# A change to a kernel

A Trainium2 kernel in Tile for eight cores. Each change is traced through the code before it is run; then its result is given, and at the end why.

## The inputs

From the reference program:

~~~python
kernel_name = 'mk_conv_seq_d1_conv_nhwc256_r2_3cfb64'
_drawn_inputs = setup_float32
def setup_float32(seed: int=0):
    np.random.seed(seed)
    _w = jnp.asarray
    def _rec_inputs():
        import jax
        import jax.numpy as jnp
        _gk = jax.random.key(0)
        x = -0.0003929 + 0.9999 * jax.random.normal(jax.random.fold_in(_gk, 1), (16, 32, 32, 128), jnp.float32)
        return x
    x = _rec_inputs()
    def _L0_conv_setup():
        import math
        import jax, jax.numpy as jnp
        import numpy as np
        B, H, W, C = (16, 32, 32, 128)
        _POS = [(-1, -1), (-1, 0), (-1, 1), (0, -1), (0, 0), (0, 1), (1, -1), (1, 0), (1, 1)]
        def _local_attn(hn, w_qkv, b_qkv):
            Bb, Hh, Ww, Cc = hn.shape
            qkv = jnp.einsum('bhwc,dc->bhwd', hn, w_qkv) + b_qkv
            q, k, v = jnp.split(qkv, 3, axis=-1)
            kp = jnp.pad(k, ((0, 0), (1, 1), (1, 1), (0, 0)))
            vp = jnp.pad(v, ((0, 0), (1, 1), (1, 1), (0, 0)))
            scale = 1.0 / math.sqrt(Cc)
            scores = jnp.stack([(q * kp[:, 1 + dy:1 + dy + Hh, 1 + dx:1 + dx + Ww, :]).sum(-1) for dy, dx in _POS], axis=-1) * scale
            w = jax.nn.softmax(scores, axis=-1)
            out = jnp.zeros_like(v)
            for i, (dy, dx) in enumerate(_POS):
                out = out + w[..., i:i + 1] * vp[:, 1 + dy:1 + dy + Hh, 1 + dx:1 + dx + Ww, :]
            return out
        key = jax.random.key(0)
        ks = jax.random.split(key, 6)
        return {'h': jax.random.normal(ks[0], (B, H, W, C), jnp.float32), 'w_perc': jax.random.normal(ks[1], (3 * C, 1, 3, 3), jnp.float32) * 0.1, 'b_perc': jnp.zeros((3 * C,), jnp.float32), 'w_up1': jax.random.normal(ks[2], (2 * C, 3 * C, 1, 1), jnp.float32) * 0.02, 'b_up1': jnp.zeros((2 * C,), jnp.float32), 'w_up2': jax.random.normal(ks[3], (C, 2 * C, 1, 1), jnp.float32) * 0.02, 'b_up2': jnp.zeros((C,), jnp.float32), 'w_qkv': jax.random.normal(ks[4], (3 * C, C), jnp.float32) * 0.02, 'b_qkv': jnp.zeros((3 * C,), jnp.float32)}
    _L0_conv_all = _L0_conv_setup()
    _L0_conv_in = {k: v for k, v in _L0_conv_all.items() if k in ('w_perc', 'b_perc', 'w_up1', 'b_up1', 'w_up2', 'b_up2', 'w_qkv', 'b_qkv')}
    del _L0_conv_all
    return {'x': x, 'L0_conv_w_perc': _L0_conv_in['w_perc'], 'L0_conv_b_perc': _L0_conv_in['b_perc'], 'L0_conv_w_up1': _L0_conv_in['w_up1'], 'L0_conv_b_up1': _L0_conv_in['b_up1'], 'L0_conv_w_up2': _L0_conv_in['w_up2'], 'L0_conv_b_up2': _L0_conv_in['b_up2'], 'L0_conv_w_qkv': _L0_conv_in['w_qkv'], 'L0_conv_b_qkv': _L0_conv_in['b_qkv']}
def setup_float32(seed=0):
    import zlib
    import numpy as np
    out = dict(_drawn_inputs(seed))
    spreads = {'L0_conv_b_perc': (0.0, 0.8),
     'L0_conv_b_up1': (0.0, 0.524),
     'L0_conv_b_up2': (0.0, 0.1),
     'L0_conv_b_qkv': (0.0, 0.1)}
    factors = {'L0_conv_w_perc': 3.011, 'L0_conv_w_up1': 2.804}
    for name, (base, spread) in spreads.items():
        noise = np.random.default_rng([zlib.crc32(name.encode()), seed]).standard_normal(out[name].shape)
        drawn = base * np.exp(spread * noise) if base else spread * noise
        out[name] = jnp.asarray(drawn.astype(out[name].dtype))
    for name, factor in factors.items():
        out[name] = (out[name] * factor).astype(out[name].dtype)
    return out
def setup_inputs():
    return {k: jnp.asarray(v).astype(jnp.bfloat16) for k, v in setup_float32(0).items()}
~~~

## The kernel

This version passes the check below.

~~~python
import math
import numpy as np
import concourse.tile as tile
from concourse import bass, mybir
from concourse.libnrt import ArmIdentity, get_fabric
BF = mybir.dt.bfloat16
F32 = mybir.dt.float32
AF = mybir.ActivationFunctionType
ALU = mybir.AluOpType
AX = mybir.AxisListType
ET = mybir.EngineType
C = 128
KR, KC = 6, 18
NK = KR * KC
SCALE = 1.0 / math.sqrt(C)
NEG = -30000.0
def input_shard_spec():
    return {"x": (("core_a", "core_b", "hbm"), None, None, None)}
def _consts():
    import ml_dtypes
    ident = np.eye(128, dtype=np.float32)
    mask = np.full((128, 2, KR, KC), NEG, np.float32)
    for p in range(128):
        lr, c = (p // 16) % 4, p % 16
        mask[p, :, lr : lr + 3, c : c + 3] = 0.0
    valid = np.zeros((128, 3, 2, 2), np.float32)
    for v in range(3):
        for k in range(2):
            for h in range(2):
                ok = np.ones((KR, KC), np.float32)
                if v == 0 and h == 0:
                    ok[0] = 0
                if v == 2 and h == 1:
                    ok[KR - 1] = 0
                if k == 0:
                    ok[:, 0] = 0
                if k == 1:
                    ok[:, KC - 1] = 0
                valid[:NK, v, k, h] = ok.reshape(-1)
    pad = np.zeros((128, 3, 2, NK), np.float32)
    for v in range(3):
        for k in range(2):
            for p in range(128):
                pad[p, v, k] = 1.0 - valid[:NK, v, k, p // 64]
    t = np.concatenate([ident, mask.reshape(128, -1), valid.reshape(128, -1), pad.reshape(128, -1)], axis=1)
    return t.astype(ml_dtypes.bfloat16)
def kernel(tc: tile.TileContext, ins: dict, outs: list) -> None:
    nc = tc.nc
    x, out = ins["x"], outs[0]
    NB = 8
    land = nc.dram_tensor("land", [8, NB, 256, C], BF, kind="Internal")
    cst_d = nc.inline_tensor(_consts())
    node = {}
    for a in range(128):
        arm = ArmIdentity(a, n=128)
        node[arm.logical] = arm
    def mask_of(src, dst):
        return get_fabric().get_dma_mask(src.pa.rid, int(src.pa.se_id), dst.pa.rid, int(dst.pa.se_id))
    with (
        tc.sbuf_pool(name="sb", bufs=1) as sb,
        tc.sbuf_pool(name="wk", bufs=2) as wk,
        tc.psum_pool(name="pcv", bufs=3) as pcv,
        tc.psum_pool(name="pa", bufs=5) as pa,
    ):
        mine = sb.tile([128, NB, 2, C], BF, name="mine")
        idt = sb.tile([128, 128], BF, name="idt")
        cst = sb.tile([128, 8 * NK + 12], BF, name="cst")
        xs = sb.tile([128, 2, 2, 4, C], BF, name="xs")
        w1 = sb.tile([128, 2, 384], BF, name="w1")
        w2 = sb.tile([128, 256], BF, name="w2")
        wq = sb.tile([128, 3, C], BF, name="wq")
        wp = sb.tile([128, 27], BF, name="wp")
        bp = sb.tile([128, 3], BF, name="bp")
        bcb = sb.tile([128, 5], BF, name="bcb")
        bvb = sb.tile([128, C], BF, name="bvb")
        xd = x.rearrange("i h w c -> i (h w) c").rearrange("i (h p s) c -> p i h s c", h=2, s=4)
        nc.sync.dma_start(out=w1[:], in_=ins["L0_conv_w_up1"].rearrange("(h d) p a b -> d h (p a b)", h=2))
        nc.scalar.dma_start(out=idt[:], in_=cst_d[:, 0:128])
        nc.sync.dma_start(out=wp[:], in_=ins["L0_conv_w_perc"].rearrange("(c j) o a b -> c (j o a b)", j=3))
        nc.sync.dma_start(out=xs[:, 0], in_=xd[:, 0])
        nc.sync.dma_start(out=bvb[:], in_=ins["L0_conv_b_qkv"][256:384].partition_broadcast(128))
        nc.gpsimd.dma_start(out=w2[:], in_=ins["L0_conv_w_up2"].rearrange("c d a b -> c (d a b)"))
        nc.sync.dma_start(out=wq[:], in_=ins["L0_conv_w_qkv"].rearrange("(t d) c -> d t c", t=3))
        nc.sync.dma_start(out=bcb[:, 0:2], in_=ins["L0_conv_b_up1"].rearrange("(h d) -> d h", h=2))
        nc.sync.dma_start(out=bp[:], in_=ins["L0_conv_b_perc"].rearrange("(c j) -> c j", j=3))
        nc.sync.dma_start(out=bcb[:, 2:3], in_=ins["L0_conv_b_up2"].rearrange("(h d) -> d h", h=1))
        nc.sync.dma_start(out=bcb[:, 3:5], in_=ins["L0_conv_b_qkv"][0:256].rearrange("(h d) -> d h", h=2))
        nc.sync.dma_start(out=xs[:, 1], in_=xd[:, 1])
        nc.sync.dma_start(out=cst[:], in_=cst_d[:, 128:])
        warm = sb.tile([128, 512], BF, name="warm")
        nc.vector.memset(warm[:], 0.0)
        wact = sb.tile([128, 1], F32, name="wact")
        nc.scalar.activation(wact[:], warm[:, 0:1], AF.Gelu)
        ident = idt[:]
        mask2 = cst[:, 0 : 2 * NK]
        valid = cst[:, 2 * NK : 12 + 2 * NK]
        padind = cst[:, 12 + 2 * NK :].rearrange("p (v k) -> p v k", v=3)
        xp = [sb.tile([128, 34, 34], BF, name=f"xp{i}") for i in range(2)]
        hp = [sb.tile([128, 34, 34], BF, name=f"hp{i}") for i in range(2)]
        qz = [sb.tile([128, 4, 768], BF, name=f"qz{i}") for i in range(2)]
        etz = [sb.tile([NK, 768], BF, name=f"etz{i}") for i in range(3)]
        hz = sb.tile([128, 2, 2, 2, 128], BF, name="hz")
        for i in range(2):
            for t in (xp[i], hp[i]):
                nc.gpsimd.memset(t[:, 0:34:33, :], 0.0)
                nc.gpsimd.memset(t[:, 1:33, 0:34:33], 0.0)
        vb = sb.tile([128, 12, 128], BF, name="vb")
        wm = pa.tile([128, 512], F32, name="wm", tag="ps")
        def warmup(k):
            for _ in range(k):
                nc.tensor.matmul(wm[:], lhsT=warm[:, 0:128], rhs=warm[:], start=True, stop=True, skip_group_check=True)
        w1t = sb.tile([128, 3, 256], BF, name="w1t")
        wpf = sb.tile([128, 3, 9], F32, name="wpf")
        def xtrans(i):
            for f in range(2):
                p = pa.tile([128, 4, 128], BF, name="xt_p", tag="ps")
                for s in range(4):
                    nc.tensor.transpose(p[:, s], xs[:, i, f, s], ident)
                dst = xp[i][:, 1 + 16 * f : 17 + 16 * f, 1:33].rearrange("c r (q s) -> c r q s", s=4)
                src = p.rearrange("c s (r q) -> c r q s", q=8)
                if f == 0 or i == 0:
                    nc.scalar.copy(out=dst, in_=src)
                else:
                    nc.vector.tensor_copy(dst, src)
        weff = sb.tile([128, 9, 256], BF, name="weff")
        prs = {}
        PT = (2, 4, 6, 8)
        def pact(t):
            pr = prs[t] = wk.tile([128, 3, 256], BF, name="pr", tag="pr", bufs=9)
            for j in range(2 if t in PT else 1):
                nc.scalar.activation(pr[:, j], w1t[:, j], AF.Copy, scale=wpf[:, j, t : t + 1])
            if t in PT:
                nc.gpsimd.tensor_tensor(pr[:, 1], pr[:, 0], pr[:, 1], ALU.add)
        def pdve(t):
            pr = prs[t]
            for j in range(2 if t in PT else 1, 3):
                nc.vector.tensor_scalar(pr[:, j], w1t[:, j], wpf[:, j, t : t + 1], None, ALU.mult)
            if t not in PT:
                nc.vector.tensor_tensor(pr[:, 1], pr[:, 1], pr[:, 2], ALU.add)
        def pfin(t):
            pr = prs[t]
            if t in PT:
                nc.vector.tensor_tensor(weff[:, t], pr[:, 2], pr[:, 1], ALU.add)
            else:
                nc.vector.tensor_tensor(weff[:, t], pr[:, 0], pr[:, 1], ALU.add)
        wt = sb.tile([128, 4, 128], BF, name="wt")
        bcol = sb.tile([128, 5], F32, name="bcol")
        beff = sb.tile([128, 2], F32, name="beff")
        sml = sb.tile([128, 3], F32, name="sml")
        bgs = sb.tile([128, 1], F32, name="bgs")
        bqrep = sb.tile([128, 128], BF, name="bqrep")
        wrep = sb.tile([128, 18], BF, name="wrep")
        maskv = sb.tile([128, 3, 2 * NK], BF, name="maskv")
        with tc.manual_schedule(engines={ET.PE, ET.Activation, ET.DVE, ET.Pool}):
            warmup(5)
            w1p = [pa.tile([128, 256], BF, name=f"w1p{j}", tag="ps") for j in range(3)]
            for j in range(3):
                for h in range(2):
                    nc.tensor.transpose(w1p[j][:, h * 128 : h * 128 + 128], w1[:, h, j:384:3], ident)
            nc.vector.tensor_copy(wpf[:], wp.rearrange("c (j t) -> c j t", j=3))
            nc.scalar.copy(out=w1t[:, 0], in_=w1p[0][:])
            nc.vector.tensor_copy(w1t[:, 1], w1p[1][:])
            nc.scalar.copy(out=w1t[:, 2], in_=w1p[2][:])
            pact(0)
            nc.gpsimd.tensor_copy(bqrep[:], bcb[:, 3:4].broadcast_to([128, 128]))
            pdve(0)
            pfin(0)
            xtrans(0)
            wt_p = pa.tile([128, 3, 128], BF, name="wt_p", tag="ps")
            for h in range(2):
                nc.tensor.transpose(wt_p[:, h], w2[:, h * 128 : h * 128 + 128], ident)
            nc.tensor.transpose(wt_p[:, 2], wq[:, 2], ident)
            a_p = pa.tile([128, 128], F32, name="a_p", tag="ps")
            nc.tensor.matmul(a_p[:], lhsT=wq[:, 0], rhs=wq[:, 1], start=True, stop=True)
            for ts in ((1, 2), (3, 4), (5, 6), (7, 8)):
                for t in ts:
                    pact(t)
                for t in ts:
                    pdve(t)
                pfin(ts[0])
                if ts[0] > 1:
                    pfin(ts[0] - 1)
            pfin(8)
            xtrans(1)
            zk = "p n (b x) -> p (n b) x"
            for i in range(2):
                nc.gpsimd.memset(qz[i].rearrange(zk, x=384)[:, :, 64:192], 0.0)
                if i == 0:
                    nc.gpsimd.tensor_tensor(vb[:], bvb[:, None, :].broadcast_to([128, 12, 128]),
                                            valid[:, :, None].broadcast_to([128, 12, 128]), ALU.mult)
                    for t in etz:
                        nc.gpsimd.memset(t.rearrange("p (b x) -> p b x", x=384)[:, :, 64:192], 0.0)
                    nc.gpsimd.memset(hz[:], 0.0)
        def conv_mm(ps, i, n, t, h, first, last):
            dy, dx = t // 3, t % 3
            r0 = 8 * n + dy
            nc.tensor.matmul(ps[:, h], lhsT=weff[:, t, h * 128 : h * 128 + 128],
                             rhs=xp[i][:, r0 : r0 + 8, dx : dx + 32],
                             start=first, stop=last, skip_group_check=True)
        sm_p = pa.tile([128, 8], F32, name="sm_p", tag="ps")
        def small():
            for h in range(2):
                for j in range(3):
                    nc.tensor.matmul(sm_p[:, h : h + 1], lhsT=w1t[:, j, h * 128 : h * 128 + 128],
                                     rhs=bp[:, j : j + 1], start=(j == 0), stop=(j == 2), skip_group_check=True)
            for j, (l, r) in enumerate(((wq[:, 1], bcb[:, 3:4]), (wq[:, 0], bcb[:, 4:5]), (bqrep[:], bcb[:, 4:5]))):
                nc.tensor.matmul(sm_p[:, 2 + j : 3 + j], lhsT=l, rhs=r, start=True, stop=True, skip_group_check=True)
        def conv_paced(i, ns):
            pss = [pcv.tile([128, 2, 256], F32, name="cv", tag="cv") for _ in ns]
            for t in (0, 1, 3, 2, 5, 4, 7, 6, 8):
                if t == 5:
                    small()
                for h in range(2):
                    for j, n in enumerate(ns):
                        conv_mm(pss[j], i, n, t, h, t == 0 and h == 0, t == 8)
            return pss
        backlog = []
        cps = {}
        def conv_gen(c):
            i, n = c // 4, c % 4
            ps = pcv.tile([128, 2, 256], F32, name="cv", tag="cv")
            cps[c] = ps
            for h in range(2):
                for t in range(9):
                    conv_mm(ps, i, n, t, h, t == 0, t == 8)
                    yield
        def conv_all():
            for c in range(3, 8):
                yield from conv_gen(c)
        work = conv_all()
        done = [0]
        def F(k):
            for _ in range(k):
                if next(work, 1) is None:
                    done[0] += 1
        hid, hbs, vs, es, ens, ets, ups, ss = {}, {}, {}, {}, {}, {}, {}, {}
        def FU(c):
            F(18 * (c - 2) - done[0])
        def G(c):
            FU(c)
            hd = wk.tile([128, 2, 256], BF, name="hid", tag="hid", bufs=4)
            for h in range(2):
                nc.scalar.activation(hd[:, h], cps[c][:, h], AF.Gelu, bias=beff[:, h : h + 1])
            hid[c] = hd
        def UA(c):
            i, n = c // 4, c % 4
            p = pa.tile([128, 256], F32, name="up_p", tag="ps")
            for h in range(2):
                nc.tensor.matmul(p[:], lhsT=wt[:, h], rhs=hid[c][:, h], start=(h == 0), stop=(h == 1))
            rows = slice(1 + 8 * n, 9 + 8 * n)
            nc.vector.scalar_tensor_tensor(
                hp[i][:, rows, 1:33], p.rearrange("c (r w) -> c r w", w=32), bcol[:, 2:3], xp[i][:, rows, 1:33],
                ALU.add, ALU.add)
            hb = wk.tile([128, 2, 8, 16], BF, name="hb", tag="hb", bufs=4)
            nc.gpsimd.tensor_copy(hb[:], hp[i][:, rows, 1:33].rearrange("c r (k w) -> c k r w", k=2))
            if n in (0, 3):
                e = n // 3
                nc.gpsimd.tensor_copy(
                    hz[:, i, e, :, 64 * e : 64 * e + 64].rearrange("c k (r w) -> c k r w", w=16),
                    hp[i][:, 1 + 8 * n + 4 * e : 5 + 8 * n + 4 * e, 1:33].rearrange("c r (k w) -> c k r w", k=2))
            hbs[c] = hb
        def UB(c):
            i, n = c // 4, c % 4
            rows = slice(1 + 8 * n, 9 + 8 * n)
            g = pa.tile([128, 256], F32, name="g_p", tag="ps")
            nc.tensor.matmul(g[:], lhsT=wt[:, 3], rhs=hp[i][:, rows, 1:33].rearrange("c r (k w) -> c k r w", k=2), start=True,
                             stop=True)
            nc.scalar.activation(qz[i][:, n].rearrange("c (b x) -> c b x", x=192)[:, :, 0:64],
                                 g.rearrange("c (b x) -> c b x", x=64), AF.Identity, bias=bgs[:], scale=SCALE)
        def SM(c):
            i, n = c // 4, c % 4
            s = pa.tile([128, 2, NK], F32, name="s_p", tag="ps")
            for k in range(2):
                for h in range(2):
                    r0, c0 = 8 * n + 4 * h, 16 * k
                    b0 = 384 * k + 128 * h
                    nc.tensor.matmul(s[:, k], lhsT=qz[i][:, n, b0 : b0 + 128],
                                     rhs=hp[i][:, r0 : r0 + KR, c0 : c0 + KC], start=(k == 0 and h == 0), stop=False,
                                     skip_group_check=True)
            sk = s.rearrange("q k (r w) -> q k r w", w=KC)
            var = 0 if n == 0 else (2 if n == 3 else 1)
            for k in range(2):
                nc.tensor.matmul(sk[:, k, :, k * (KC - 1)], lhsT=hbs[c][:, k].rearrange("c a b -> c (a b)"),
                                 rhs=wrep[:, 0:KR], start=False, stop=False, skip_group_check=True)
                if var != 1:
                    nc.tensor.matmul(sk[:, k, 0 if var == 0 else KR - 1, 1 - k : KC - k], lhsT=hz[:, i, var // 2, k],
                                     rhs=wrep[:, 0 : KC - 1], start=False, stop=False, skip_group_check=True)
            nc.tensor.matmul(s[:], lhsT=ident, rhs=maskv[:, var], start=False, stop=True, skip_group_check=True)
            nm = wk.tile([128, 2], F32, name="nm", tag="nm", bufs=4)
            nc.vector.tensor_reduce(nm[:], s[:], AX.X, ALU.max, negate=True)
            ss[c] = (s, nm)
        def VV(c):
            i, n = c // 4, c % 4
            hw = wk.tile([128, 4, KR, KC], BF, name="hw", tag="hw", bufs=3)
            for k in range(2):
                for h in range(2):
                    r0, c0 = 8 * n + 4 * h, 16 * k
                    nc.gpsimd.tensor_copy(hw[:, 2 * k + h], hp[i][:, r0 : r0 + KR, c0 : c0 + KC])
            vp = pa.tile([NK, 4, 128], F32, name="v_p", tag="ps")
            for w in range(4):
                nc.tensor.matmul(vp[:, w], lhsT=hw[:, w].rearrange("c a b -> c (a b)"), rhs=wt[:, 2],
                                 start=True, stop=True, skip_group_check=True)
            v = wk.tile([NK, 4, 128], BF, name="v", tag="v", bufs=4)
            var = 0 if n == 0 else (2 if n == 3 else 1)
            nc.vector.tensor_tensor(v[:], vp[:], vb[0:NK, 4 * var : 4 * var + 4], ALU.add)
            vs[c] = v
        def EX(c):
            s, nm = ss[c]
            e = wk.tile([128, 2, NK], BF, name="e", tag="e", bufs=3)
            d = wk.tile([128, 2], F32, name="d", tag="d", bufs=3)
            for k in range(2):
                nc.scalar.activation(e[:, k], s[:, k], AF.Exp, bias=nm[:, k : k + 1], accum_out=d[:, k : k + 1])
            rd = wk.tile([128, 2], F32, name="rd", tag="rd", bufs=3)
            nc.vector.reciprocal(rd[:], d[:])
            en = wk.tile([128, 2, NK], BF, name="en", tag="en", bufs=3)
            for k in range(2):
                nc.vector.tensor_scalar(en[:, k], e[:, k], rd[:, k : k + 1], None, ALU.mult)
            ens[c] = en
        def TT(c):
            etp = pa.tile([NK, 2, 128], BF, name="et_p", tag="ps")
            for k in range(2):
                nc.tensor.transpose(etp[:, k], ens[c][:, k], ident)
            et = etz[c % 3]
            nc.scalar.copy(out=et.rearrange("p (b x) -> p b x", x=192)[:, :, 0:64],
                           in_=etp.rearrange("p k (h x) -> p (k h) x", x=64))
            ets[c] = et
        def OO(c):
            o = pa.tile([128, 2, 128], F32, name="o_p", tag="ps")
            for k in range(2):
                for h in range(2):
                    b0 = 384 * k + 128 * h
                    nc.tensor.matmul(o[:, k], lhsT=ets[c][:, b0 : b0 + 128], rhs=vs[c][:, 2 * k + h],
                                     start=(k == 0 and h == 0), stop=False, skip_group_check=True)
            for k in range(2):
                nc.tensor.matmul(o[:, k], lhsT=hbs[c][:, k].rearrange("c a b -> c (a b)"), rhs=ident,
                                 start=False, stop=True, skip_group_check=True)
            nc.vector.tensor_copy(mine[:, c], o[:])
            send(c)
            store(c)
        l5 = land.rearrange("rk m (r k q) c -> rk m r q k c", r=8, k=2, q=16)
        od = out.rearrange("(rk i) (br r) k c -> rk (i br) (r k c)", rk=8, r=8)
        ld = land.rearrange("rk m p c -> rk m (p c)")
        with tc.collective(replica_groups=[list(range(8))], shared_outs=[land[:]], sems=NB) as cc:
            def send(m):
                for arm in tc.SwitchCoreId([ET.Pool], n=128):
                    r = arm.logical % 8
                    dst = node[arm.logical - r]
                    cc.remote_dma(l5[r, m], mine[:, m], remote_sem=cc.sems[m], pid=dst.pa.pnc,
                                  routing_id=dst.pa.rid, dma_engine_mask=mask_of(arm, dst))
                    if r == 0:
                        tot = sum(bin(mask_of(node[arm.logical + q], dst)).count("1") for q in range(8))
                        cc.wait_inc(cc.sems[m], tot, acquire=[land[:, m]])
            def store(m):
                for arm in tc.SwitchCoreId([ET.SP], n=128):
                    if arm.logical % 8 == 0:
                        nc.sync.dma_start(out=od[:, m].rearrange("a (b c) -> a b c", b=16),
                                          in_=ld[:, m].rearrange("a (b c) -> a b c", b=16))
            with tc.manual_schedule(engines={ET.Activation}):
                for c, ps in enumerate(conv_paced(0, [0, 1, 2])):
                    cps[c] = ps
                nc.scalar.copy(out=wt[:, 0:3], in_=wt_p[:])
                nc.vector.tensor_copy(wt[:, 3], a_p[:])
                nc.vector.tensor_copy(bcol[:], bcb[:])
                nc.vector.tensor_tensor(beff[:], sm_p[:, 0:2], bcol[:, 0:2], ALU.add)
                nc.vector.tensor_scalar(sml[:], sm_p[:, 2:5], -SCALE, None, ALU.mult)
                nc.vector.tensor_scalar(bgs[:], sml[:, 0:1], -1.0, None, ALU.mult)
                nc.vector.tensor_copy(wrep[:], sml[:, 1:2].broadcast_to([128, 18]))
                for v in range(3):
                    nc.vector.scalar_tensor_tensor(maskv[:, v], padind[:, v], sml[:, 2:3], mask2, ALU.mult, ALU.add)
                G(0); G(1); UA(0); G(2); UA(1); UB(0); UB(1); G(3); UA(2); UB(2); UA(3); UB(3)
                SM(0); EX(0); VV(0); SM(1); EX(1); VV(1); TT(0); SM(2); EX(2); VV(2); TT(1); OO(0)
                G(4); TT(2); OO(1); UA(4); SM(3); VV(3); G(5); OO(2); UB(4); UA(5); UB(5); SM(4); VV(4)
                EX(3); EX(4); TT(3); TT(4); OO(3); OO(4)
                G(6); UA(6); UB(6); G(7); SM(5); VV(5)
                EX(5); UA(7); UB(7); SM(6); TT(5); VV(6); EX(6); OO(5); SM(7); VV(7); TT(6); EX(7); OO(6); TT(7); OO(7)
~~~

## The check

Each version is built for the chip and then run in the instruction-level simulator with its race detector on. The run must end, and the outputs must be finite and agree with the reference within bounds. A version can fail by a data race, a semaphore race, a deadlock, NaN or inf, wrong values, a read of memory that it has not written, or a refusal by the build. The simulator fills memory that was never written with NaN and refuses most reads of bytes that still belong to an earlier tile. Tile gives a tile its slot at its first write; tiles of one tag take their slots in the order in which the code first writes them, while other ready work may be reordered; a deadlock over slots is found when the kernel is built. The race detector takes semaphore waits and drains, with what follows from them, as order. Queue order serves between TensorE's matmuls and transposes, except in the row-tile case below; on another engine it does not order a compute instruction's write after an earlier compute instruction's read, whatever the distance. It also counts as data races, when nothing orders them, two engines on one PSUM bank and 32-partition quadrant, reads included; two matmuls from different row tiles of one tiling mode into one bank and quadrant; and two Pool instructions in which different Q7 cores both read or both write the same 16 partitions, the cores being counted from each operand's start partition. A wait on an engine's compute instruction covers its earlier compute instructions. Most reads of SBUF or PSUM bytes last written under another tensor's name are refused, padding included.

## Change 1, to the kernel above

~~~diff
--- before.py
+++ after.py
@@ -14,6 +14,17 @@
 NK = KR * KC
 SCALE = 1.0 / math.sqrt(C)
 NEG = -30000.0
+ORDER = (
+    "GE0 GE2 CV30 CV31 UP0 GE1 UP2 H0 CV32 CV33 H2 CV34 CV35 HW1 UP1 GM0 CV36 H1 GQ0a CV40 HB2 CV41 HB0 "
+    "CV37 CV38 HB1 CV42 GE3 HW0 CV43 VM1 GM1 CV44 VE1 GQ1a CV45 CV46 GM2 SM1 SM0 MX1 CV50 EX1 MX0 CV60 "
+    "VM0 UP3 GQ2a EN1 CV51 EX0 CV47 H3 CV61 CV52 HW3 TM1 CV48 ET1v SM2 VE0 CV53 HW2 GM3 GE4 CV54 CV55 HB3 "
+    "VM3 GQ3a CV56 VE3 CV62 SM3 MX2 CV63 EN0 CV70 EX2 CV64 MX3 CV65 UP4 EX3 CV66 H4 CV71 CV57 EN3 HB4 "
+    "CV67 CV58 EN2 OM1 CV72 GE5 OE1v CV73 GM4 TM3 SD1 CV74 GQ4a UP5 ET3a CV68 H5 TM0 VM2 GE6 ET0v HB5 GM5 "
+    "VE2 SM4 HW4 UP6 GQ5v CV75 H6 OM3 MX4 HW5 SM5 OE3v EX4 OM0 MX5 TM2 HB6 VM4 OE0v EX5 SD3 CV76 ET2v "
+    "CV77 EN4 CV78 GM6 EN5 VM5 TM4 OM2 VE5 GE7 OE2v TM5 SD2 ET5a UP7 ET4a OM5 GQ6a H7 SD0 OE5v GM7 SM6 "
+    "HW6 VE4 GQ7a MX6 HB7 VM6 OM4 SD5 SM7 EX6 HW7 MX7 OE4a EN6 EX7 SD4 VE6 TM6 VM7 ET6a EN7 OM6 VE7 TM7 "
+    "OE6a ET7a SD6 OM7 OE7v SD7 "
+)
 def input_shard_spec():
     return {"x": (("core_a", "core_b", "hbm"), None, None, None)}
 def _consts():
@@ -42,7 +53,7 @@
         for k in range(2):
             for p in range(128):
                 pad[p, v, k] = 1.0 - valid[:NK, v, k, p // 64]
-    t = np.concatenate([ident, mask.reshape(128, -1), valid.reshape(128, -1), pad.reshape(128, -1)], axis=1)
+    t = np.concatenate([ident, valid.reshape(128, -1), mask.reshape(128, -1), pad.reshape(128, -1)], axis=1)
     return t.astype(ml_dtypes.bfloat16)
 def kernel(tc: tile.TileContext, ins: dict, outs: list) -> None:
     nc = tc.nc
@@ -63,8 +74,8 @@
         tc.psum_pool(name="pa", bufs=5) as pa,
     ):
         mine = sb.tile([128, NB, 2, C], BF, name="mine")
-        idt = sb.tile([128, 128], BF, name="idt")
-        cst = sb.tile([128, 8 * NK + 12], BF, name="cst")
+        idt = sb.tile([128, 140], BF, name="idt")
+        cst = sb.tile([128, 8 * NK], BF, name="cst")
         xs = sb.tile([128, 2, 2, 4, C], BF, name="xs")
         w1 = sb.tile([128, 2, 384], BF, name="w1")
         w2 = sb.tile([128, 256], BF, name="w2")
@@ -75,7 +86,7 @@
         bvb = sb.tile([128, C], BF, name="bvb")
         xd = x.rearrange("i h w c -> i (h w) c").rearrange("i (h p s) c -> p i h s c", h=2, s=4)
         nc.sync.dma_start(out=w1[:], in_=ins["L0_conv_w_up1"].rearrange("(h d) p a b -> d h (p a b)", h=2))
-        nc.scalar.dma_start(out=idt[:], in_=cst_d[:, 0:128])
+        nc.scalar.dma_start(out=idt[:], in_=cst_d[:, 0:140])
         nc.sync.dma_start(out=wp[:], in_=ins["L0_conv_w_perc"].rearrange("(c j) o a b -> c (j o a b)", j=3))
         nc.sync.dma_start(out=xs[:, 0], in_=xd[:, 0])
         nc.sync.dma_start(out=bvb[:], in_=ins["L0_conv_b_qkv"][256:384].partition_broadcast(128))
@@ -86,24 +97,25 @@
         nc.sync.dma_start(out=bcb[:, 2:3], in_=ins["L0_conv_b_up2"].rearrange("(h d) -> d h", h=1))
         nc.sync.dma_start(out=bcb[:, 3:5], in_=ins["L0_conv_b_qkv"][0:256].rearrange("(h d) -> d h", h=2))
         nc.sync.dma_start(out=xs[:, 1], in_=xd[:, 1])
-        nc.sync.dma_start(out=cst[:], in_=cst_d[:, 128:])
+        nc.sync.dma_start(out=cst[:], in_=cst_d[:, 140:])
         warm = sb.tile([128, 512], BF, name="warm")
         nc.vector.memset(warm[:], 0.0)
         wact = sb.tile([128, 1], F32, name="wact")
         nc.scalar.activation(wact[:], warm[:, 0:1], AF.Gelu)
-        ident = idt[:]
+        ident = idt[:, 0:128]
+        valid = idt[:, 128:140]
         mask2 = cst[:, 0 : 2 * NK]
-        valid = cst[:, 2 * NK : 12 + 2 * NK]
-        padind = cst[:, 12 + 2 * NK :].rearrange("p (v k) -> p v k", v=3)
+        padind = cst[:, 2 * NK :].rearrange("p (v k) -> p v k", v=3)
         xp = [sb.tile([128, 34, 34], BF, name=f"xp{i}") for i in range(2)]
         hp = [sb.tile([128, 34, 34], BF, name=f"hp{i}") for i in range(2)]
         qz = [sb.tile([128, 4, 768], BF, name=f"qz{i}") for i in range(2)]
         etz = [sb.tile([NK, 768], BF, name=f"etz{i}") for i in range(3)]
         hz = sb.tile([128, 2, 2, 2, 128], BF, name="hz")
-        for i in range(2):
-            for t in (xp[i], hp[i]):
-                nc.gpsimd.memset(t[:, 0:34:33, :], 0.0)
-                nc.gpsimd.memset(t[:, 1:33, 0:34:33], 0.0)
+        def pads(t):
+            nc.gpsimd.memset(t[:, 0:34:33, :], 0.0)
+            nc.gpsimd.memset(t[:, 1:33, 0:34:33], 0.0)
+        def zeroq(i):
+            nc.gpsimd.memset(qz[i].rearrange("p n (b x) -> p (n b) x", x=384)[:, :, 64:192], 0.0)
         vb = sb.tile([128, 12, 128], BF, name="vb")
         wm = pa.tile([128, 512], F32, name="wm", tag="ps")
         def warmup(k):
@@ -151,6 +163,32 @@
         bqrep = sb.tile([128, 128], BF, name="bqrep")
         wrep = sb.tile([128, 18], BF, name="wrep")
         maskv = sb.tile([128, 3, 2 * NK], BF, name="maskv")
+        def conv_mm(ps, i, n, t, h, first, last):
+            dy, dx = t // 3, t % 3
+            r0 = 8 * n + dy
+            nc.tensor.matmul(ps[:, h], lhsT=weff[:, t, h * 128 : h * 128 + 128],
+                             rhs=xp[i][:, r0 : r0 + 8, dx : dx + 32],
+                             start=first, stop=last, skip_group_check=True)
+        cps = {}
+        sm_l = []
+        def small():
+            sm_p = pa.tile([128, 8], F32, name="sm_p", tag="ps")
+            sm_l.append(sm_p)
+            for h in range(2):
+                for j in range(3):
+                    nc.tensor.matmul(sm_p[:, h : h + 1], lhsT=w1t[:, j, h * 128 : h * 128 + 128],
+                                     rhs=bp[:, j : j + 1], start=(j == 0), stop=(j == 2), skip_group_check=True)
+            for j, (l, r) in enumerate(((wq[:, 1], bcb[:, 3:4]), (wq[:, 0], bcb[:, 4:5]), (bqrep[:], bcb[:, 4:5]))):
+                nc.tensor.matmul(sm_p[:, 2 + j : 3 + j], lhsT=l, rhs=r, start=True, stop=True, skip_group_check=True)
+        def conv_paced():
+            for c in range(3):
+                cps[c] = pcv.tile([128, 2, 256], F32, name="cv", tag="cv")
+            for t in (0, 1, 3, 2, 5, 4, 7, 6, 8):
+                if t == 6:
+                    small()
+                for h in range(2):
+                    for c in range(3):
+                        conv_mm(cps[c], 0, c, t, h, t == 0 and h == 0, t == 8)
         with tc.manual_schedule(engines={ET.PE, ET.Activation, ET.DVE, ET.Pool}):
             warmup(5)
             w1p = [pa.tile([128, 256], BF, name=f"w1p{j}", tag="ps") for j in range(3)]
@@ -162,6 +200,10 @@
             nc.vector.tensor_copy(w1t[:, 1], w1p[1][:])
             nc.scalar.copy(out=w1t[:, 2], in_=w1p[2][:])
             pact(0)
+            pads(xp[0])
+            zeroq(0)
+            nc.gpsimd.tensor_tensor(vb[:], bvb[:, None, :].broadcast_to([128, 12, 128]),
+                                    valid[:, :, None].broadcast_to([128, 12, 128]), ALU.mult)
             nc.gpsimd.tensor_copy(bqrep[:], bcb[:, 3:4].broadcast_to([128, 128]))
             pdve(0)
             pfin(0)
@@ -172,9 +214,13 @@
             nc.tensor.transpose(wt_p[:, 2], wq[:, 2], ident)
             a_p = pa.tile([128, 128], F32, name="a_p", tag="ps")
             nc.tensor.matmul(a_p[:], lhsT=wq[:, 0], rhs=wq[:, 1], start=True, stop=True)
+            extra = [lambda: pads(xp[1]), lambda: pads(hp[0]),
+                     lambda: [nc.gpsimd.memset(t.rearrange("p (b x) -> p b x", x=384)[:, :, 64:192], 0.0) for t in etz],
+                     lambda: (nc.gpsimd.memset(hz[:], 0.0), pads(hp[1]), zeroq(1))]
             for ts in ((1, 2), (3, 4), (5, 6), (7, 8)):
                 for t in ts:
                     pact(t)
+                extra.pop(0)()
                 for t in ts:
                     pdve(t)
                 pfin(ts[0])
@@ -182,103 +228,77 @@
                     pfin(ts[0] - 1)
             pfin(8)
             xtrans(1)
-            zk = "p n (b x) -> p (n b) x"
-            for i in range(2):
-                nc.gpsimd.memset(qz[i].rearrange(zk, x=384)[:, :, 64:192], 0.0)
-                if i == 0:
-                    nc.gpsimd.tensor_tensor(vb[:], bvb[:, None, :].broadcast_to([128, 12, 128]),
-                                            valid[:, :, None].broadcast_to([128, 12, 128]), ALU.mult)
-                    for t in etz:
-                        nc.gpsimd.memset(t.rearrange("p (b x) -> p b x", x=384)[:, :, 64:192], 0.0)
-                    nc.gpsimd.memset(hz[:], 0.0)
-        def conv_mm(ps, i, n, t, h, first, last):
-            dy, dx = t // 3, t % 3
-            r0 = 8 * n + dy
-            nc.tensor.matmul(ps[:, h], lhsT=weff[:, t, h * 128 : h * 128 + 128],
-                             rhs=xp[i][:, r0 : r0 + 8, dx : dx + 32],
-                             start=first, stop=last, skip_group_check=True)
-        sm_p = pa.tile([128, 8], F32, name="sm_p", tag="ps")
-        def small():
-            for h in range(2):
-                for j in range(3):
-                    nc.tensor.matmul(sm_p[:, h : h + 1], lhsT=w1t[:, j, h * 128 : h * 128 + 128],
-                                     rhs=bp[:, j : j + 1], start=(j == 0), stop=(j == 2), skip_group_check=True)
-            for j, (l, r) in enumerate(((wq[:, 1], bcb[:, 3:4]), (wq[:, 0], bcb[:, 4:5]), (bqrep[:], bcb[:, 4:5]))):
-                nc.tensor.matmul(sm_p[:, 2 + j : 3 + j], lhsT=l, rhs=r, start=True, stop=True, skip_group_check=True)
-        def conv_paced(i, ns):
-            pss = [pcv.tile([128, 2, 256], F32, name="cv", tag="cv") for _ in ns]
-            for t in (0, 1, 3, 2, 5, 4, 7, 6, 8):
-                if t == 5:
-                    small()
-                for h in range(2):
-                    for j, n in enumerate(ns):
-                        conv_mm(pss[j], i, n, t, h, t == 0 and h == 0, t == 8)
-            return pss
-        backlog = []
-        cps = {}
-        def conv_gen(c):
-            i, n = c // 4, c % 4
-            ps = pcv.tile([128, 2, 256], F32, name="cv", tag="cv")
-            cps[c] = ps
-            for h in range(2):
-                for t in range(9):
-                    conv_mm(ps, i, n, t, h, t == 0, t == 8)
-                    yield
-        def conv_all():
-            for c in range(3, 8):
-                yield from conv_gen(c)
-        work = conv_all()
-        done = [0]
-        def F(k):
-            for _ in range(k):
-                if next(work, 1) is None:
-                    done[0] += 1
-        hid, hbs, vs, es, ens, ets, ups, ss = {}, {}, {}, {}, {}, {}, {}, {}
-        def FU(c):
-            F(18 * (c - 2) - done[0])
-        def G(c):
-            FU(c)
-            hd = wk.tile([128, 2, 256], BF, name="hid", tag="hid", bufs=4)
-            for h in range(2):
-                nc.scalar.activation(hd[:, h], cps[c][:, h], AF.Gelu, bias=beff[:, h : h + 1])
-            hid[c] = hd
-        def UA(c):
-            i, n = c // 4, c % 4
-            p = pa.tile([128, 256], F32, name="up_p", tag="ps")
-            for h in range(2):
-                nc.tensor.matmul(p[:], lhsT=wt[:, h], rhs=hid[c][:, h], start=(h == 0), stop=(h == 1))
-            rows = slice(1 + 8 * n, 9 + 8 * n)
+            conv_paced()
+            nc.scalar.copy(out=wt[:, 0:3], in_=wt_p[:])
+            nc.vector.tensor_copy(wt[:, 3], a_p[:])
+            nc.vector.tensor_copy(bcol[:], bcb[:])
+            nc.vector.tensor_tensor(beff[:], sm_l[0][:, 0:2], bcol[:, 0:2], ALU.add)
+            nc.vector.tensor_scalar(sml[:], sm_l[0][:, 2:5], -SCALE, None, ALU.mult)
+            nc.vector.tensor_scalar(bgs[:], sml[:, 0:1], -1.0, None, ALU.mult)
+            nc.vector.tensor_copy(wrep[:], sml[:, 1:2].broadcast_to([128, 18]))
+            for v in range(3):
+                nc.vector.scalar_tensor_tensor(maskv[:, v], padind[:, v], sml[:, 2:3], mask2, ALU.mult, ALU.add)
+        hid, hbs, vs, ens, ets, up, gp, sp, vp, tp, op, ex, hws = [{} for _ in range(13)]
+        def loc(c):
+            n = c % 4
+            return c // 4, n, slice(1 + 8 * n, 9 + 8 * n), 0 if n == 0 else (2 if n == 3 else 1)
+        def CV(c, k):
+            if k == 0:
+                cps[c] = pcv.tile([128, 2, 256], F32, name="cv", tag="cv")
+            for q in (2 * k, 2 * k + 1):
+                conv_mm(cps[c], c // 4, c % 4, q % 9, q // 9, q % 9 == 0, q % 9 == 8)
+        def GE(c):
+            hid[c] = wk.tile([128, 2, 256], BF, name="hid", tag="hid", bufs=6)
+            for h in range(2):
+                nc.scalar.activation(hid[c][:, h], cps[c][:, h], AF.Gelu, bias=beff[:, h : h + 1])
+        def UP(c):
+            up[c] = pa.tile([128, 256], F32, name="up_p", tag="ps")
+            for h in range(2):
+                nc.tensor.matmul(up[c][:], lhsT=wt[:, h], rhs=hid[c][:, h], start=(h == 0), stop=(h == 1))
+        def H(c):
+            i, n, rows, var = loc(c)
             nc.vector.scalar_tensor_tensor(
-                hp[i][:, rows, 1:33], p.rearrange("c (r w) -> c r w", w=32), bcol[:, 2:3], xp[i][:, rows, 1:33],
+                hp[i][:, rows, 1:33], up[c].rearrange("c (r w) -> c r w", w=32), bcol[:, 2:3], xp[i][:, rows, 1:33],
                 ALU.add, ALU.add)
-            hb = wk.tile([128, 2, 8, 16], BF, name="hb", tag="hb", bufs=4)
-            nc.gpsimd.tensor_copy(hb[:], hp[i][:, rows, 1:33].rearrange("c r (k w) -> c k r w", k=2))
+        def HB(c):
+            i, n, rows, var = loc(c)
+            hbs[c] = wk.tile([128, 2, 8, 16], BF, name="hb", tag="hb", bufs=8)
+            nc.gpsimd.tensor_copy(hbs[c][:], hp[i][:, rows, 1:33].rearrange("c r (k w) -> c k r w", k=2))
             if n in (0, 3):
                 e = n // 3
                 nc.gpsimd.tensor_copy(
                     hz[:, i, e, :, 64 * e : 64 * e + 64].rearrange("c k (r w) -> c k r w", w=16),
                     hp[i][:, 1 + 8 * n + 4 * e : 5 + 8 * n + 4 * e, 1:33].rearrange("c r (k w) -> c k r w", k=2))
-            hbs[c] = hb
-        def UB(c):
-            i, n = c // 4, c % 4
-            rows = slice(1 + 8 * n, 9 + 8 * n)
-            g = pa.tile([128, 256], F32, name="g_p", tag="ps")
-            nc.tensor.matmul(g[:], lhsT=wt[:, 3], rhs=hp[i][:, rows, 1:33].rearrange("c r (k w) -> c k r w", k=2), start=True,
-                             stop=True)
-            nc.scalar.activation(qz[i][:, n].rearrange("c (b x) -> c b x", x=192)[:, :, 0:64],
-                                 g.rearrange("c (b x) -> c b x", x=64), AF.Identity, bias=bgs[:], scale=SCALE)
+        def GM(c):
+            i, n, rows, var = loc(c)
+            gp[c] = pa.tile([128, 256], F32, name="g_p", tag="ps")
+            nc.tensor.matmul(gp[c][:], lhsT=wt[:, 3], rhs=hp[i][:, rows, 1:33].rearrange("c r (k w) -> c k r w", k=2),
+                             start=True, stop=True)
+        def GQ(c, act):
+            i, n, rows, var = loc(c)
+            dst = qz[i][:, n].rearrange("c (b x) -> c b x", x=192)[:, :, 0:64]
+            src = gp[c].rearrange("c (b x) -> c b x", x=64)
+            if act:
+                nc.scalar.activation(dst, src, AF.Identity, bias=bgs[:], scale=SCALE)
+            else:
+                nc.vector.tensor_scalar(dst, src, SCALE, bgs[:], ALU.mult, ALU.add)
+        def HW(c):
+            i, n, rows, var = loc(c)
+            hws[c] = wk.tile([128, 4, KR, KC], BF, name="hw", tag="hw", bufs=6)
+            for k in range(2):
+                for h in range(2):
+                    r0, c0 = 8 * n + 4 * h, 16 * k
+                    nc.gpsimd.tensor_copy(hws[c][:, 2 * k + h], hp[i][:, r0 : r0 + KR, c0 : c0 + KC])
         def SM(c):
-            i, n = c // 4, c % 4
-            s = pa.tile([128, 2, NK], F32, name="s_p", tag="ps")
-            for k in range(2):
-                for h in range(2):
-                    r0, c0 = 8 * n + 4 * h, 16 * k
-                    b0 = 384 * k + 128 * h
+            i, n, rows, var = loc(c)
+            s = sp[c] = pa.tile([128, 2, NK], F32, name="s_p", tag="ps")
+            for k in range(2):
+                for h in range(2):
+                    r0, c0, b0 = 8 * n + 4 * h, 16 * k, 384 * k + 128 * h
                     nc.tensor.matmul(s[:, k], lhsT=qz[i][:, n, b0 : b0 + 128],
                                      rhs=hp[i][:, r0 : r0 + KR, c0 : c0 + KC], start=(k == 0 and h == 0), stop=False,
                                      skip_group_check=True)
             sk = s.rearrange("q k (r w) -> q k r w", w=KC)
-            var = 0 if n == 0 else (2 if n == 3 else 1)
             for k in range(2):
                 nc.tensor.matmul(sk[:, k, :, k * (KC - 1)], lhsT=hbs[c][:, k].rearrange("c a b -> c (a b)"),
                                  rhs=wrep[:, 0:KR], start=False, stop=False, skip_group_check=True)
@@ -286,46 +306,46 @@
                     nc.tensor.matmul(sk[:, k, 0 if var == 0 else KR - 1, 1 - k : KC - k], lhsT=hz[:, i, var // 2, k],
                                      rhs=wrep[:, 0 : KC - 1], start=False, stop=False, skip_group_check=True)
             nc.tensor.matmul(s[:], lhsT=ident, rhs=maskv[:, var], start=False, stop=True, skip_group_check=True)
-            nm = wk.tile([128, 2], F32, name="nm", tag="nm", bufs=4)
-            nc.vector.tensor_reduce(nm[:], s[:], AX.X, ALU.max, negate=True)
-            ss[c] = (s, nm)
-        def VV(c):
-            i, n = c // 4, c % 4
-            hw = wk.tile([128, 4, KR, KC], BF, name="hw", tag="hw", bufs=3)
-            for k in range(2):
-                for h in range(2):
-                    r0, c0 = 8 * n + 4 * h, 16 * k
-                    nc.gpsimd.tensor_copy(hw[:, 2 * k + h], hp[i][:, r0 : r0 + KR, c0 : c0 + KC])
-            vp = pa.tile([NK, 4, 128], F32, name="v_p", tag="ps")
+        def MX(c):
+            ex[c] = wk.tile([128, 2], F32, name="nm", tag="nm", bufs=8)
+            nc.vector.tensor_reduce(ex[c][:], sp[c][:], AX.X, ALU.max, negate=True)
+        def EX(c):
+            e = wk.tile([128, 2, NK], BF, name="e", tag="e", bufs=6)
+            d = wk.tile([128, 2], F32, name="d", tag="d", bufs=6)
+            for k in range(2):
+                nc.scalar.activation(e[:, k], sp[c][:, k], AF.Exp, bias=ex[c][:, k : k + 1], accum_out=d[:, k : k + 1])
+            ens[c] = (e, d)
+        def EN(c):
+            e, d = ens[c]
+            rd = wk.tile([128, 2], F32, name="rd", tag="rd", bufs=4)
+            nc.vector.reciprocal(rd[:], d[:])
+            for k in range(2):
+                nc.vector.tensor_scalar(e[:, k], e[:, k], rd[:, k : k + 1], None, ALU.mult)
+        def VM(c):
+            vp[c] = pa.tile([NK, 4, 128], F32, name="v_p", tag="ps")
             for w in range(4):
-                nc.tensor.matmul(vp[:, w], lhsT=hw[:, w].rearrange("c a b -> c (a b)"), rhs=wt[:, 2],
+                nc.tensor.matmul(vp[c][:, w], lhsT=hws[c][:, w].rearrange("c a b -> c (a b)"), rhs=wt[:, 2],
                                  start=True, stop=True, skip_group_check=True)
-            v = wk.tile([NK, 4, 128], BF, name="v", tag="v", bufs=4)
-            var = 0 if n == 0 else (2 if n == 3 else 1)
-            nc.vector.tensor_tensor(v[:], vp[:], vb[0:NK, 4 * var : 4 * var + 4], ALU.add)
-            vs[c] = v
-        def EX(c):
-            s, nm = ss[c]
-            e = wk.tile([128, 2, NK], BF, name="e", tag="e", bufs=3)
-            d = wk.tile([128, 2], F32, name="d", tag="d", bufs=3)
-            for k in range(2):
-                nc.scalar.activation(e[:, k], s[:, k], AF.Exp, bias=nm[:, k : k + 1], accum_out=d[:, k : k + 1])
-            rd = wk.tile([128, 2], F32, name="rd", tag="rd", bufs=3)
-            nc.vector.reciprocal(rd[:], d[:])
-            en = wk.tile([128, 2, NK], BF, name="en", tag="en", bufs=3)
-            for k in range(2):
-                nc.vector.tensor_scalar(en[:, k], e[:, k], rd[:, k : k + 1], None, ALU.mult)
-            ens[c] = en
-        def TT(c):
-            etp = pa.tile([NK, 2, 128], BF, name="et_p", tag="ps")
-            for k in range(2):
-                nc.tensor.transpose(etp[:, k], ens[c][:, k], ident)
-            et = etz[c % 3]
-            nc.scalar.copy(out=et.rearrange("p (b x) -> p b x", x=192)[:, :, 0:64],
-                           in_=etp.rearrange("p k (h x) -> p (k h) x", x=64))
-            ets[c] = et
-        def OO(c):
-            o = pa.tile([128, 2, 128], F32, name="o_p", tag="ps")
+        def VE(c):
+            i, n, rows, var = loc(c)
+            vs[c] = wk.tile([NK, 4, 128], BF, name="v", tag="v", bufs=6)
+            nc.vector.tensor_tensor(vs[c][:], vp[c][:], vb[0:NK, 4 * var : 4 * var + 4], ALU.add)
+        def TM(c):
+            tp[c] = pa.tile([NK, 2, 128], BF, name="et_p", tag="ps")
+            for k in range(2):
+                nc.tensor.transpose(tp[c][:, k], ens[c][0][:, k], ident)
+        tcount = [0]
+        def ET_(c, act):
+            et = ets[c] = etz[tcount[0] % len(etz)]
+            tcount[0] += 1
+            dst = et.rearrange("p (b x) -> p b x", x=192)[:, :, 0:64]
+            src = tp[c].rearrange("p k (h x) -> p (k h) x", x=64)
+            if act:
+                nc.scalar.copy(out=dst, in_=src)
+            else:
+                nc.vector.tensor_copy(dst, src)
+        def OM(c):
+            o = op[c] = pa.tile([128, 2, 128], F32, name="o_p", tag="ps")
             for k in range(2):
                 for h in range(2):
                     b0 = 384 * k + 128 * h
@@ -334,9 +354,11 @@
             for k in range(2):
                 nc.tensor.matmul(o[:, k], lhsT=hbs[c][:, k].rearrange("c a b -> c (a b)"), rhs=ident,
                                  start=False, stop=True, skip_group_check=True)
-            nc.vector.tensor_copy(mine[:, c], o[:])
-            send(c)
-            store(c)
+        def OE(c, act):
+            if act:
+                nc.scalar.copy(out=mine[:, c], in_=op[c][:])
+            else:
+                nc.vector.tensor_copy(mine[:, c], op[c][:])
         l5 = land.rearrange("rk m (r k q) c -> rk m r q k c", r=8, k=2, q=16)
         od = out.rearrange("(rk i) (br r) k c -> rk (i br) (r k c)", rk=8, r=8)
         ld = land.rearrange("rk m p c -> rk m (p c)")
@@ -355,21 +377,18 @@
                     if arm.logical % 8 == 0:
                         nc.sync.dma_start(out=od[:, m].rearrange("a (b c) -> a b c", b=16),
                                           in_=ld[:, m].rearrange("a (b c) -> a b c", b=16))
-            with tc.manual_schedule(engines={ET.Activation}):
-                for c, ps in enumerate(conv_paced(0, [0, 1, 2])):
-                    cps[c] = ps
-                nc.scalar.copy(out=wt[:, 0:3], in_=wt_p[:])
-                nc.vector.tensor_copy(wt[:, 3], a_p[:])
-                nc.vector.tensor_copy(bcol[:], bcb[:])
-                nc.vector.tensor_tensor(beff[:], sm_p[:, 0:2], bcol[:, 0:2], ALU.add)
-                nc.vector.tensor_scalar(sml[:], sm_p[:, 2:5], -SCALE, None, ALU.mult)
-                nc.vector.tensor_scalar(bgs[:], sml[:, 0:1], -1.0, None, ALU.mult)
-                nc.vector.tensor_copy(wrep[:], sml[:, 1:2].broadcast_to([128, 18]))
-                for v in range(3):
-                    nc.vector.scalar_tensor_tensor(maskv[:, v], padind[:, v], sml[:, 2:3], mask2, ALU.mult, ALU.add)
-                G(0); G(1); UA(0); G(2); UA(1); UB(0); UB(1); G(3); UA(2); UB(2); UA(3); UB(3)
-                SM(0); EX(0); VV(0); SM(1); EX(1); VV(1); TT(0); SM(2); EX(2); VV(2); TT(1); OO(0)
-                G(4); TT(2); OO(1); UA(4); SM(3); VV(3); G(5); OO(2); UB(4); UA(5); UB(5); SM(4); VV(4)
-                EX(3); EX(4); TT(3); TT(4); OO(3); OO(4)
-                G(6); UA(6); UB(6); G(7); SM(5); VV(5)
-                EX(5); UA(7); UB(7); SM(6); TT(5); VV(6); EX(6); OO(5); SM(7); VV(7); TT(6); EX(7); OO(6); TT(7); OO(7)
+            fn = dict(CV=CV, GE=GE, UP=UP, H=H, HB=HB, GM=GM, GQ=GQ, HW=HW, SM=SM, MX=MX, EX=EX, EN=EN, VM=VM, VE=VE,
+                      TM=TM, ET=ET_, OM=OM, OE=OE)
+            with tc.manual_schedule(engines={ET.Activation, ET.PE, ET.DVE, ET.Pool}):
+                for tok in ORDER.split():
+                    name = tok.rstrip("0123456789av")
+                    c, rest = int(tok[len(name)]), tok[len(name) + 1 :]
+                    if name == "SD":
+                        send(c)
+                        store(c)
+                    elif name == "CV":
+                        CV(c, int(rest))
+                    elif rest:
+                        fn[name](c, rest == "a")
+                    else:
+                        fn[name](c)
~~~

### Trace

1. The hunks, in diff order.
- `ORDER` is added: a token list that drives four engines.
- `_consts` moves `valid` in front of `mask`.
- `idt` becomes [128,140] and `cst` becomes [128,8*NK]; the two DMAs split at column 140.
- `ident`, `valid`, `mask2` and `padind` are re-sliced.
- `pads` and `zeroq` replace the loose memsets of xp, hp and qz.
- `conv_mm`, `small` and `conv_paced` move up. `sm_p` is now made in `small`, before t == 6.
- The pads, zeroq, vb, etz and hz writes are spread through the weight phase, in part by `extra`.
- The wt, bcol, beff and maskv setup joins the first manual block.
- G/UA/UB/SM/VV/EX/TT/OO are split into CV, GE, UP, H, HB, GM, GQ, HW, SM, MX, EX, EN, VM, VE, TM, ET, OM, OE. The wk counts grow, `en` is now written into `e`, and etz rotates by `tcount`.
- The final block runs the tokens with PE, Activation, DVE and Pool all manual.

2. Constants. The columns are ident 128, valid 3·2·2 = 12, mask 2·108 = 216, pad 3·2·108 = 648. `cst_d[:, 0:140]` holds ident and valid. The remainder, 864 = 8·108, fits `cst`. `padind` starts at 216 with 648 columns and divides by v=3 into 216 each. Every re-sliced name reads the bytes meant for it.

3. Setup PSUM, tag "ps", five slots. `wm` ends with `warmup(5)`, and the three `w1p` end at the w1t copies. The two xt_p of image 0 end at their copies. `wt_p` and `a_p` then live until the copies after `conv_paced`. `xtrans(1)` adds two tiles, whose copies are written before `conv_paced`, and `small` adds `sm_p`. That is at most five, and no allocation waits on a later-written reader. `sm_l[0]` is read after `small()` appends it.

4. Convolution tiles, tag "cv", three slots. c=0,1,2 are filled by `conv_paced`. `CV30` follows GE0 and GE2, `CV40` and `CV50` follow GE1, `CV60` follows GE3 and `CV70` follows GE4. GE3 comes after CV38, GE4 after CV48, GE5 after CV58, GE6 after CV68 and GE7 after CV78. With q = 2k and 2k+1, k = 0..8 covers 18 matmuls: q=9 lands at t=0, h=1 with `start` set. By then h=0 of that bank is complete, and since clearing the bits leaves the data (the Trainium skill's PSUM page), the first half survives.

5. Does the ORDER ever need a sixth "ps" tile? Pairs are UP→H, GM→GQ, SM→EX, VM→VE, TM→ET, OM→OE.
- First trips: UP0, UP2 live (2); after H2, 0; UP1, GM0 (2); after GQ0a, 0.
- Middle: GM2, SM1, SM0 (3); EX1; VM0, UP3 give 4 (GM2, SM0, VM0, UP3); then GQ2a, EX0, H3 leave VM0.
- Peak: after ET2v only VM4 is live; GM6, VM5, TM4, OM2 bring it to 5. VE5 and OE2v drop it to 3 before TM5 makes 4.
- Last: SM6, VM6, OM4, SM7 make 4 and drain by EX6, OE4a, EX7 and VE6.
So there is no slot cycle in "ps".

6. etz rotation is in token order: ET1, ET3, ET0, ET2, ET5, ET4, ET6, ET7. ET2 reuses ET1's buffer after OM1, ET5 follows OM3, ET4 follows OM0, ET6 follows OM2 and ET7 follows OM5. The readers are all written earlier, so Tile sees an ordinary write after read.

7. Does each token follow the writers of what it reads? hp interior rows come only from `H(c)`, rows `slice(1 + 8 * n, 9 + 8 * n)`, columns 1:33. `pads` writes only rows 0 and 33 and columns 0 and 33.
`HW(c)` copies `hp[i][:, r0 : r0 + KR, c0 : c0 + KC]` with r0 = 8n + 4h, KR = 6.
- HW0: rows 0..5 and 4..9. It needs H0 and H1, and both precede it.
- HW1: n=1, rows 8..13 and 12..17. It needs row 8 from H0, rows 9..16 from H1 and row 17 from H2.

8. The tokens there are "UP0 GE1 UP2 H0 CV32 CV33 H2 CV34 CV35 HW1 UP1 GM0 CV36 H1". HW1 stands before UP1 and H1. Can the scheduler put H1 first? The dependency comes from program order: HW1's read is traced first, so H1's write of rows 9..16 is a write after read and must wait for HW1. Nothing else writes hp[0] rows 9..16, columns 1..32. Could the parser mean another c? `"HW1".rstrip("0123456789av")` gives "HW", and `int(tok[2])` is 1, so c=1, i=0. The suspicion stands: HW1 copies interior elements never written. hp[0] sits in the bufs=1 pool `sb`, and nothing printed places an earlier tile under it, so the bytes hold the simulator's NaN fill.

9. Where it goes: hws[1] holds NaN. `VM1` feeds it as lhsT to `vp[1]`, VE1 adds vb, and OM1 multiplies by the attention weights, zero weights included, which does not remove NaN. OE1v and SD1 carry it to the output.

10. The other reads of hp. HW3 (rows 24..33) follows H2 and H3. HW2 (16..25) follows H1, H2 and H3. HW4 follows H4 and H5. HW5 (8..17 of image 1) follows H6. HW6 follows H7, and HW7 comes later. SM1 reads rows 8..17 after H1; SM2 comes after H3, SM4 after H5, SM5 after H6 and SM6 after H7. GM1 and HB1 follow H1. Only HW1 is early.

11. Operand legality: GQ5v is a DVE `tensor_scalar` from PSUM into SBUF with `bgs` as pointer scalar, one PSUM tensor input. The OE "a" forms are ScalarE copies from PSUM. Pool touches SBUF only. EN writes `e` over its own input at equal addresses. These close.

12. Forecast: slots, constants and rotation hold, so no build cycle is expected. The certain fault on every schedule is HW1 copying rows 9..16 before H1 writes them. It is a read before write of a partly written tile. The fill of such memory is NaN and the refusal is reserved for bytes of an earlier tile, so the failure should show as NaN at or just after HW1 and in the output. The neighbouring label, a read of never-written memory, names the same cause.

Verdict before the run: it produces NaN or inf (chance of passing: 3 in 100).

### Result

The version read memory that it had not written, or went out of bounds.

~~~text
concourse.bass_interp.WorkerFailure: Worker process crashed during simulation: 1 (exit code 1), 2 (exit code 1), 3 (exit code 1), 4 (exit code 1), 5 (exit code 1), 6 (exit code 1), 7 (exit code 1), 8 (exit code 1)
Worker 1 raised RuntimeError: Attempt to read data for sbuf tensor hp0_137 (id: 21) accessed memory that's partially uninitialized
(The other workers' errors are in this exception's `raised`, and on stderr.)
~~~

## Trying a fix

Step 8 found it: the message's hp0_137 is the kernel's hp[0], and the partly uninitialized bytes are rows 9..16, columns 1..32, which HW1 copies before H1 writes them. The repair moves that one token of ORDER behind H1, still ahead of VM1.

~~~diff
--- before.py
+++ after.py
@@ -16,5 +16,5 @@
 NEG = -30000.0
 ORDER = (
-    "GE0 GE2 CV30 CV31 UP0 GE1 UP2 H0 CV32 CV33 H2 CV34 CV35 HW1 UP1 GM0 CV36 H1 GQ0a CV40 HB2 CV41 HB0 "
+    "GE0 GE2 CV30 CV31 UP0 GE1 UP2 H0 CV32 CV33 H2 CV34 CV35 UP1 GM0 CV36 H1 HW1 GQ0a CV40 HB2 CV41 HB0 "
     "CV37 CV38 HB1 CV42 GE3 HW0 CV43 VM1 GM1 CV44 VE1 GQ1a CV45 CV46 GM2 SM1 SM0 MX1 CV50 EX1 MX0 CV60 "
     "VM0 UP3 GQ2a EN1 CV51 EX0 CV47 H3 CV61 CV52 HW3 TM1 CV48 ET1v SM2 VE0 CV53 HW2 GM3 GE4 CV54 CV55 HB3 "
~~~

HW1 now follows H0, H1 and H2, the writers of rows 8..17, and precedes its reader VM1. Every other HW, SM, GM and HB token also follows its H tokens. The order of tile first writes is unchanged within each tag, so "hw" still rotates alike and "ps" peaks at five. The remaining risk is a race or slot fault past the point where the first run stopped. Chance of passing: 90 in 100.

The patched version passed the check.

The pass confirms that the early `HW1` was the fault that stopped the run; the patched version was not run on a chip. The patch cures it: `HW1` now depends on `H1`, and `H1` no longer waits for `HW1`'s read. It gives up only `HW1`'s place ahead of `UP1`, `GM0`, `CV36` and `H1`, and `HB2` and `HB0` stay behind it on Pool. Any place after `H1` and before `VM1` satisfies the same dependencies.

## Why change 1 failed

The deciding rule is Tile's: it takes dependencies in the order in which the code writes the accesses. A read traced before a write makes that write wait for the read, never the reverse. The refusal itself comes from the message. The original kernel was protected because `UA(0)`, `UA(1)` and `UA(2)` all preceded `VV(1)`.

A chip would go wrong too (not run): `HW1` would copy whatever bytes lay there into `hws[1]`, which `VM1` uses for `vp[1]`.

The trace in hindsight. Steps 7 and 8 decided it, and they hold. The cause was reached, but the predicted form was not.

Step 12 is false in "the refusal is reserved for bytes of an earlier tile" and in "the failure should show as NaN", though it named the label that came as the neighbouring one. Step 9 is false in "OE1v and SD1 carry it to the output": the failing run stopped at the read.

The forecast of no slot cycle bore out at the build. The `etz` rotation of step 6, which the failing run stopped too early to test, passed in the patched version. No second fault was named, and none showed.

To carry over. When a kernel is reordered by a token list, check each halo read against the writers of its neighbouring row blocks too: `HW1` needs `H0`, `H1` and `H2`, and a dependency tracker cannot supply a write traced later.
